# A change to a kernel

A Trainium2 kernel in raw Bass. Each change is traced through the code before it is run; then its result is given, and at the end why.

## The inputs

From the reference program:

~~~python
kernel_name = 'mk_conv_preact_d4_conv_nchw2048_r4_1588b6'
~~~

The reference program's inputs, by name, type and shape:

~~~text
x: float32 [4, 512, 16, 32]
L0_conv_gate_w: float32 [8, 512]
L0_conv_w1: float32 [8, 1024, 512]
L0_conv_w2: float32 [8, 512, 1024]
L0_conv_w3: float32 [8, 1024, 512]
L1_conv_w3: float32 [512, 1, 3]
L1_conv_w7: float32 [512, 1, 7]
L1_conv_w15: float32 [512, 1, 15]
L1_conv_w_mix: float32 [32, 96]
L2_conv_w3: float32 [512, 1, 3]
L2_conv_w7: float32 [512, 1, 7]
L2_conv_w15: float32 [512, 1, 15]
L2_conv_w_mix: float32 [32, 96]
L3_conv_w3: float32 [512, 1, 3]
L3_conv_w7: float32 [512, 1, 7]
L3_conv_w15: float32 [512, 1, 15]
L3_conv_w_mix: float32 [32, 96]
~~~

## The kernel

This version passes the check below. Parts that the changes do not touch are left out, as marked.

~~~python
import concourse.bass as bass
from concourse import mybir
from contextlib import ExitStack
from dataclasses import dataclass
P = 128
BATCH, SEQ, D, F, E = 4, 512, 512, 1024, 8
QUARTERS = SEQ // P
TILES = BATCH * QUARTERS
TOKENS = BATCH * SEQ
TOP_K = 2
KD = D // P
KF = F // P
# ... lines 13 to 15 left out
MAX_BLOCKS = (TOP_K * TOKENS + E * (P - 1)) // P
COLUMNS = MAX_BLOCKS + 3
# ... lines 18 to 27 left out
PAIR = 2
# ... lines 29 to 106 left out
BANKS = 5
# ... lines 108 to 131 left out
        def sem(name):
            return ctx.enter_context(nc.semaphore(name))
# ... lines 134 to 169 left out
def experts_part(nc, block, lasting_ctx, x, gate_wT, w13T, w2T, acc, taps, mixT, filters, lasting):
# ... lines 171 to 179 left out
    with ExitStack() as ctx:
# ... lines 181 to 183 left out
            return ctx.enter_context(nc.psum_tensor(name, shape, f32))
        def sem(name):
            return lasting_ctx.enter_context(nc.semaphore(name))
        front = sb("front", [P, 2 * KD * 2 * F + KD * P], f32r)
        w13_hi, w13_lo = (front[:, n * KD * 2 * F:(n + 1) * KD * 2 * F].rearrange("p (k t n) -> p k t n", k=KD, t=2) for n in range(2))
        xT_hi = front[:, 2 * KD * 2 * F:].rearrange("p (k n) -> p k n", k=KD)
        rows = sb("rows", [P, TILES, D])
        w13_raw = sb("w13_raw", [P, KD, 2, F])
        w2_raw = sb("w2_raw", [P, KF, D])
        w2_hi = sb("w2_hi", [P, KF, D], f32r)
        w2_lo = sb("w2_lo", [P, KF, D], f32r)
        hT_hi = sb("hT_hi", [P, KF, P], f32r)
        hT_lo = sb("hT_lo", [P, KF, P], f32r)
        xT_lo = sb("xT_lo", [P, KD, P], f32r)
        block_row = sb("block_row", [P, D])
        silu = sb("silu", [P, F])
        hidden = sb("hidden", [P, F])
        from_row = sb("from_row", [P, COLUMNS], i32)
        fetch = sb("fetch", [P, 1], i32)
        gate_sb = sb("gate_sb", [P, KD, HD])
        logits_T = sb("logits_T", [P, SEQ])
        pick_expert = sb("pick_expert", [P, E])
        early_w2 = w2_raw[:, :, :].rearrange("p k n -> p (k n)")
        late_rows = rows[:, :, :].rearrange("p i n -> p (i n)")
        filter_sb = late_rows[:, 0:4 * LAGS].rearrange("p (i s n) -> p i s n", i=2, s=2)
        taps_sb = late_rows[:, 4 * LAGS:4 * LAGS + CHUNKS * sum(SCALES)].rearrange("p (c k) -> p c k", c=CHUNKS)
        mix_at = 4 * LAGS + CHUNKS * sum(SCALES)
        mix_sb = late_rows[:, mix_at:mix_at + CHUNKS * 3 * HD].rearrange("p (c s d) -> p c s d", c=CHUNKS, s=3)
        gate_xT = early_w2.rearrange("p (s k n) -> p s k n", s=2, k=KD)
        place = w2_hi[:, :, :].rearrange("p k n -> p (k n)").rearrange("p (j i s) -> p j i s", j=TOP_K, s=P)
        id_block = w2_lo[:, :, :].rearrange("p k n -> p (k n)")[:, 0:TOP_K * TILES * COLUMNS].rearrange(
            "p (j i c) -> p j i c", j=TOP_K, i=TILES)
        at_block = late_rows[:, 0:TOP_K * TILES * COLUMNS].rearrange("p (j i c) -> p j i c", j=TOP_K, i=TILES)
        weight_block = w2_lo[:, :, :].rearrange("p k n -> p (k n)")[:, TOP_K * TILES * COLUMNS:(1 + PARTS_OF_WEIGHT) * TOP_K * TILES * COLUMNS].rearrange(
            "p (j i v c) -> p j i v c", j=TOP_K, i=TILES, v=PARTS_OF_WEIGHT)
        weight_part = sb("weight_part", [P, PARTS_OF_WEIGHT, TOP_K, TILES], f32r)
        pad_row = y_row[:, :]
        row_id = sb("row_id", [P, COLUMNS])
        no_row = sb("no_row", [P, COLUMNS])
        bn = sb("bn", [P, BATCH, QUARTERS, 6])
        mv = sb("mv", [P, BATCH, 2])
        gmv = sb("gmv", [P, BATCH, 2])
        dev = sb("dev", [P, BATCH, 2])
        rstd = sb("rstd", [P, BATCH, 4])
        ids = sb("ids", [P, TILES])
        pad_id = sb("pad_id", [P, 1])
        rev = sb("rev", [P, E])
        thresholds = sb("thresholds", [P, TILES])
        eq, score, pick1, pick2, lg2, mask, slot = (
            hidden[:, n * P:(n + 1) * P].rearrange("p (i e) -> p i e", e=E) for n in range(7))
        both_picks, both_slots = (hidden[:, n * P:(n + 2) * P].rearrange("p (j i e) -> p j i e", j=TOP_K, e=E) for n in (2, 0))
        restart, totals, running = (
            silu[:, n * P:(n + 1) * P].rearrange("p (e i) -> p e i", i=TILES) for n in range(3))
        from_here, ones, slot_row = (silu[:, n * P:(n + 1) * P] for n in range(3, 6))
        best = silu[:, 6 * P:7 * P].rearrange("p (n i) -> p n i", n=8)
        over = silu[:, 7 * P:8 * P].rearrange("p (e n) -> p e n", e=E)
        nblocks = sb("nblocks", [P, 4, E])
        slot_id = sb("slot_id", [P, TOP_K, TILES], i32)
        slot_low = sb("slot_low", [P, TOP_K, TILES])
        slot_base = sb("slot_base", [P, TOP_K, TILES])
        block_row_at = sb("block_row_at", [P, COLUMNS])
        pick_weight = sb("pick_weight", [P, TOP_K, TILES])
        pair_end_ok = lasting.pair_end_ok
        pair_over = sb("pair_over", [1, PAIR, TILES])
        pair_end = sb("pair_end", [1, PAIR])
        xT_ps = ps("xT_ps", [P, 512])
        gate_ps = ps("gate_ps", [P, 2, 512])
        up_ps = ps("up_ps", [P, 2, 512])
        hT_ps = ps("hT_ps", [P, KF, P])
        y_ps = ps("y_ps", [P, 512])
        def logits_bank(b):
            return up_ps[:, 0, :] if b == BATCH - 1 else y_ps
        gate_banks = [gate_ps[:, n, :] for n in range(2)] + [
            hT_ps[:, n * 4:n * 4 + 4, :].rearrange("p k n -> p (k n)") for n in range(2)]
        x_in = [sem(f"x_in{b}") for b in range(BATCH)]
        gate_in = sem("gate_in")
        acc_ready = sem("acc_ready")
        consts = sem("consts")
        pool_step = sem("pool_step")
        d_step = sem("d_step")
        averaged = sem("averaged")
        stat_ps = sem("stat_ps")
        centred = sem("centred")
        rooted = sem("rooted")
        normed = sem("normed")
        gxT_ps = sem("gxT_ps")
        gxT_sb = sem("gxT_sb")
        gate_done = sem("gate_done")
        pick_expert_ok = sem("pick_expert_ok")
        logits_T_ok = sem("logits_T_ok")
        logits = sem("logits")
        ranks = sem("ranks")
        mask_ready = sem("mask_ready")
        gap_ready = sem("gap_ready")
# ... lines 278 to 284 stand in the diff
        route_ok = sem("route_ok")
        fetch_ok = sem("fetch_ok")
        put_ok = sem("put_ok")
        normal_out = sem("normal_out")
        w13_in = [sem(f"w13_in{k}") for k in range(KD)]
        w2_in = [sem(f"w2_in{k}") for k in range(2)]
        w13_hi_ok = sem("w13_hi_ok")
        w2_hi_ok = sem("w2_hi_ok")
        row_in = sem("row_in")
        xT_done = sem("xT_done")
        xT_hi_ok = sem("xT_hi_ok")
        xT_ok = sem("xT_ok")
        silu_ok = sem("silu_ok")
        hidden_ok = sem("hidden_ok")
        hT_done = sem("hT_done")
        hT_hi_ok = sem("hT_hi_ok")
        hT_ok = sem("hT_ok")
        y_ok = sem("y_ok")
        values_ok = sem("values_ok")
        y_free = sem("y_free")
        passed = sem("passed")
        taps_in = sem("taps_in")
        filter_zero = sem("filter_zero")
        product_ok = sem("product_ok")
        filter_hi_ok = sem("filter_hi_ok")
        filter_ok = sem("filter_ok")
        def by_group(q):
            return filters[q, :, q * HD:q * HD + CHUNKS * P // HD * 2 * LAGS].rearrange("r (a n) -> r a n", n=2 * LAGS)
        def load_w13(eng, e, k):
            eng.dma_start(w13_raw[:, k], w13T[bass.ds(e, 1), k].rearrange("o p t n -> (o p) t n"))\
               .then_inc(w13_in[k], 16)
        def load_w2(eng, e, half):
            k = slice(half * KF // 2, (half + 1) * KF // 2)
            eng.dma_start(w2_raw[:, k], w2T[bass.ds(e, 1), :, k].rearrange("o p t n -> (o p) t n"))\
               .then_inc(w2_in[half], 16)
        def all_blocks(eng, new_expert, body, after_first):
            def one_expert(e, first):
                if not isinstance(e, int):
                    new_expert(e, first)
                body(e, first, True)
                after_first(e, first)
                last = last_block_of(eng, table, e)
                with eng.If(last > first):
                    with eng.Fori(first + 1, last + 1) as g:
                        body(e, g, False)
            one_expert(0, 0)
            with eng.Fori(1, E) as e:
                one_expert(e, last_block_of(eng, table, e - 1) + 1)
        @block.sync
        def _(sp):
            for b in range(BATCH):
                sp.dma_start(rows[:, b * QUARTERS:(b + 1) * QUARTERS, 0:D], x_rows[b]).then_inc(x_in[b], 16)
            for k in range(KD):
                load_w13(sp, 0, k)
            for b in range(BATCH):
                sp.wait_ge(normed, b + 1)
                sp.dma_start(normal_rows[b], rows[:, b * QUARTERS:(b + 1) * QUARTERS, 0:D]).then_inc(normal_out, 16)
            sp.wait_ge(normal_out, 16 * BATCH)
            sp.wait_ge(logits, BATCH)
            sp.dma_start(taps_sb, taps).then_inc(taps_in, 16)
            sp.dma_start(mix_sb, mixT).then_inc(taps_in, 16)
            for half in range(2):
                load_w2(sp, 0, half)
            sp.wait_ge(xT_done, 1)
            with sp.Fori(1, E) as e:
                for k in range(KD):
                    sp.wait_ge(w13_ok, (e - 1) * KD + k + 1)
                    if k >= 2:
# ... lines 353 to 364 left out
        def _(pool):
            steps = [0]
            def step(ins):
                steps[0] += 1
                ins.then_inc(pool_step, 1)
                pool.wait_ge(pool_step, steps[0])
# ... lines 371 to 390 left out
            step(nc.gpsimd.iota(ids[:, :].rearrange("p (b q) -> p b q", q=QUARTERS),
                                pattern=[[SEQ, BATCH], [1, QUARTERS]], base=1, channel_multiplier=QUARTERS,
                                allow_small_or_imprecise_dtypes=True))
            step(nc.gpsimd.iota(block_row_at[:, :], pattern=[[P, COLUMNS]], base=0, channel_multiplier=0,
# ... lines 395 to 397 left out
            step(nc.gpsimd.iota(thresholds[:, :], pattern=[[P, TILES]], base=0, channel_multiplier=0,
                                allow_small_or_imprecise_dtypes=True))
            step(nc.gpsimd.memset(thresholds[:, 0:1], -1.0))
            step(nc.gpsimd.iota(slot_row, pattern=[[1, P]], base=0, channel_multiplier=0,
# ... lines 402 to 445 left out
        def _(act):
            act.sem_inc(y_ok, FREE)
            act.dma_start(gate_sb[:, :, :], gate_wT).then_inc(gate_in, 16)
            def root(b):
                act.wait_ge(rooted, 2 * b + 1)
                nc.scalar.activation(rstd[:, b, 1:2], rstd[:, b, 0:1], ACT.Sqrt).then_inc(rooted, 1)
            def copy_gate_xT(b, chunks):
                if b >= 2 and 0 in chunks:
                    act.wait_ge(gate_done, b - 1)
                for k in chunks:
                    act.wait_ge(gxT_ps, KD * b + k + 1)
                    nc.scalar.activation(gate_xT[:, b % 2, k, :], gate_banks[k], ACT.Copy).then_inc(gxT_sb, 1)
            def copy_logits_T(b):
                act.wait_ge(gate_done, b + 1)
                if b:
                    act.wait_ge(logits, b)
                nc.scalar.activation(logits_T[:, :], xT_ps[:, :], ACT.Copy).then_inc(logits_T_ok, 1)
            root(0)
            for b in range(BATCH):
                copy_gate_xT(b, range(KD - 1))
                if b + 1 < BATCH:
                    root(b + 1)
                copy_gate_xT(b, [KD - 1])
                copy_logits_T(b)
            def split_w13(e, g0, chunks=range(KD)):
                for k in chunks:
                    act.wait_ge(w13_in[k], 16 * (e + 1))
                    if not isinstance(e, int):
                        act.wait_ge(up_done, g0 * KD + (k + 1 - KD))
                    nc.scalar.activation(w13_hi[:, k], w13_raw[:, k], ACT.Copy).then_inc(w13_hi_ok, 1)
            split_w13(0, 0, range(2))
            act.wait_ge(gap_ready, 1)
            nc.scalar.activation(best[:, 3, :], best[:, 2, :], ACT.Exp).then_inc(exped, 1)
            def split_w2(e, g0):
                if not isinstance(e, int):
                    act.wait_ge(down_done, g0 + FREE)
                for half in range(2):
                    act.wait_ge(w2_in[half], 16 * (e + 1))
                    k = slice(half * KF // 2, (half + 1) * KF // 2)
                    nc.scalar.activation(w2_hi[:, k], w2_raw[:, k], ACT.Copy).then_inc(w2_hi_ok, 1)
            def after_first(e, g0):
                split_w2(e, g0)
                if not isinstance(e, int):
                    for i in range(2):
                        act.wait_ge(product_ok, e * 2 + (i - 1))
                        nc.scalar.activation(filter_sb[:, i, 0].bitcast(f32r), filter_sb[:, i, 1], ACT.Copy).then_inc(filter_hi_ok, 1)
            def xT_high(g):
                act.wait_ge(xT_done, g + 1)
                nc.scalar.activation(xT_hi[:, :, :].rearrange("p a n -> p (a n)"), xT_ps[:, :], ACT.Copy).then_inc(xT_hi_ok, 1)
            def hT_high(g):
                act.wait_ge(hT_done, g + 1)
                act.wait_ge(down_done, g + FREE)
                nc.scalar.activation(hT_hi[:, :, :], hT_ps[:, :, :], ACT.Copy).then_inc(hT_hi_ok, 1)
            def weigh_y(g):
                act.wait_ge(down_done, g + 1 + FREE)
                act.wait_ge(y_free, g + 1)
                nc.scalar.activation(y_row[:, :], y_ps[:, :], ACT.Copy,
                                     scale=row_value[:, bass.ds(g + 1, 1)]).then_inc(y_ok, 1)
            def body(e, g, first):
                if not isinstance(g, int):
                    with act.If(g > 1):
                        weigh_y(g - 2)
                    hT_high(g - 1)
                act.wait_ge(up_done, KD * (g + 1))
                if not isinstance(g, int):
                    act.wait_ge(hidden_ok, g)
                nc.scalar.activation(silu[:, :].rearrange("p (a n) -> p a n", a=2), gate_ps[:, :, :], ACT.Silu).then_inc(silu_ok, 1)
                xT_high(g + 1)
# ... lines 514 to 519 stand in the diff
                                     lasting.whole[:, None, 0:HD].to_broadcast([P, LAGS // HD, HD]), ACT.Copy, scale=0.0).then_inc(filter_zero, 1)
            act.wait_ge(table_ready, 1)
            xT_high(0)
            all_blocks(act, split_w13, body, after_first)
            g = last_block_of(act, table, E - 1)
            weigh_y(g - 1)
            hT_high(g)
            weigh_y(g)
        @block.vector
        def _(dve):
            steps = [0]
            def step(ins):
                steps[0] += 1
                ins.then_inc(d_step, 1)
                dve.wait_ge(d_step, steps[0])
            def flush():
                dve.wait_ge(d_step, steps[0])
            def count(ins):
                steps[0] += 1
                ins.then_inc(d_step, 1)
            def lane_sums(b, quarters):
                dve.wait_ge(x_in[b], 16)
                for q in quarters:
                    count(nc.vector.bn_stats(bn[:, b, q, :], rows[:, b * QUARTERS + q, 0:D]))
            def lane_averages(b):
                flush()
                nc.vector.bn_aggr(mv[:, b, :], bn[:, b, :, :].rearrange("p q s -> p (q s)")).then_inc(averaged, 1)
            def deviation(b):
                dve.wait_ge(stat_ps, 2 * b + 1)
                step(nc.vector.tensor_copy(gmv[:, b, :], up_ps[:, 0, 2 * b:2 * b + 2]))
                step(nc.vector.tensor_scalar(dev[:, b, 0:1], mv[:, b, 0:1], gmv[:, b, 0:1], None, ALU.subtract))
                nc.vector.tensor_tensor(dev[:, b, 1:2], dev[:, b, 0:1], dev[:, b, 0:1], ALU.mult).then_inc(centred, 1)
            def variance(b):
                dve.wait_ge(stat_ps, 2 * b + 2)
                nc.vector.tensor_scalar(rstd[:, b, 0:1], up_ps[:, 1, b:b + 1], gmv[:, b, 1:2], EPS, ALU.add, ALU.add).then_inc(rooted, 1)
            def normalise(b):
                dve.wait_ge(rooted, 2 * b + 2)
                step(nc.vector.reciprocal(rstd[:, b, 2:3], rstd[:, b, 1:2]))
                r = rows[:, b * QUARTERS:(b + 1) * QUARTERS, 0:D]
                nc.vector.tensor_scalar(r, r, gmv[:, b, 0:1], rstd[:, b, 2:3], ALU.subtract, ALU.mult).then_inc(normed, 1)
            dve.sem_inc(filters_out, FILTERS_FREE)
            early, late = range(QUARTERS // 2), range(QUARTERS // 2, QUARTERS)
            dve.wait_ge(consts, 1)
            nc.vector.tensor_reduce(pick_expert[:, :], ident[:, :].rearrange("p (k e) -> p e k", k=KD)[:, 0:E, :], axis=AX.X, op=ALU.add).then_inc(pick_expert_ok, 1)
            lane_sums(0, early)
            lane_sums(0, late)
            lane_averages(0)
            lane_sums(1, early)
            deviation(0)
            lane_sums(1, late)
            lane_averages(1)
            for b in range(2, BATCH):
                variance(b - 2)
                lane_sums(b, early)
                deviation(b - 1)
                normalise(b - 2)
                lane_sums(b, late)
                lane_averages(b)
            variance(BATCH - 2)
            deviation(BATCH - 1)
            normalise(BATCH - 2)
            variance(BATCH - 1)
            normalise(BATCH - 1)
            dve.wait_ge(consts, 3)
            def pick(source, top, which, onehot, t):
                bc = [P, t.stop - t.start, E]
                step(nc.vector.tensor_reduce(best[:, top, t], source[:, t], axis=AX.X, op=ALU.max))
                step(nc.vector.tensor_tensor(eq[:, t, :], source[:, t], best[:, top, t, None].to_broadcast(bc), ALU.is_equal))
# ... lines 588 to 594 stand in the diff
                pick(lg, 0, 6, pick1, t)
                step(nc.vector.scalar_tensor_tensor(lg2[:, t, :], pick1[:, t, :], LOW, lg[:, t], ALU.mult, ALU.add))
                pick(lg2, 1, 7, pick2, t)
                nc.vector.tensor_tensor(mask[:, t, :], pick1[:, t, :], pick2[:, t, :], ALU.add).then_inc(mask_ready, 1)
            nc.vector.tensor_tensor(best[:, 2, :], best[:, 1, :], best[:, 0, :], ALU.subtract).then_inc(gap_ready, 1)
            def weigh_picks():
                dve.wait_ge(exped, 1)
                step(nc.vector.tensor_scalar(best[:, 4, :], best[:, 3, :], 1.0, None, ALU.add))
                step(nc.vector.reciprocal(best[:, 5, :], best[:, 4, :]))
                step(nc.vector.tensor_tensor(pick_weight[:, 1, :], best[:, 3, :], best[:, 5, :], ALU.mult))
                step(nc.vector.tensor_copy(pick_weight[:, 0, :], best[:, 5, :]))
                step(nc.vector.tensor_copy(weight_part[:, 0], pick_weight[:, :, :]))
                count(nc.vector.tensor_tensor(weight_part[:, 1], pick_weight[:, :, :], weight_part[:, 0].bitcast(f32), ALU.subtract))
            dve.wait_ge(ranks, 2)
            step(nc.vector.tensor_copy(totals[:, :, :], hT_ps[:, 4, :].rearrange("p (i e) -> p e i", e=E)))
            step(nc.vector.tensor_tensor_scan(running[:, :, :].rearrange("p e i -> p (e i)"),
                                              restart[:, :, :].rearrange("p e i -> p (e i)"),
                                              totals[:, :, :].rearrange("p e i -> p (e i)"), 0.0, ALU.mult, ALU.add))
            step(nc.vector.tensor_tensor(over[:, :, :], running[:, :, TILES - 1:TILES].to_broadcast([P, E, TILES]),
                                         thresholds[:, None, :].to_broadcast([P, E, TILES]), ALU.is_gt))
            step(nc.vector.tensor_reduce(nblocks[:, 0, :], over[:, :, :], axis=AX.X, op=ALU.add))
            step(nc.vector.tensor_tensor_scan(nblocks[:, 1, :], ones[:, 0:E], nblocks[:, 0, :], 0.0, ALU.mult, ALU.add))
            step(nc.vector.tensor_tensor(nblocks[:, 2, :], nblocks[:, 1, :], nblocks[:, 0, :], ALU.subtract))
            nc.vector.tensor_scalar(table[0:1, 0:E], nblocks[0:1, 1, :], 1.0, None, ALU.subtract).then_inc(table_ready, 1)
            for b in range(PAIR):
                end = (b + 1) * QUARTERS
                count(nc.vector.tensor_scalar(pair_over[0:1, b, :], thresholds[0:1, :], running[0:1, E - 1, end - 1:end], None, ALU.is_lt))
            step(nc.vector.tensor_scalar(nblocks[:, 3, :], nblocks[:, 2, :], float(P), None, ALU.mult))
            step(nc.vector.tensor_tensor(running[:, :, :], running[:, :, :], nblocks[:, 3, :, None].to_broadcast([P, E, TILES]), ALU.add))
            step(nc.vector.tensor_tensor(slot[:, :, :], running[:, :, :].rearrange("p e i -> p i e"),
                                         hT_ps[:, 0, :].rearrange("p (i e) -> p i e", e=E), ALU.subtract))
            step(nc.vector.tensor_tensor(both_slots, slot[:, None, :, :].to_broadcast([P, TOP_K, TILES, E]), both_picks, ALU.mult))
            step(nc.vector.tensor_reduce(best[:, 6:8, :], both_slots, axis=AX.X, op=ALU.add))
            step(nc.vector.tensor_copy(slot_id[:, :, :], best[:, 6:8, :]))
            step(nc.vector.tensor_scalar(slot_id[:, :, :], slot_id[:, :, :], P - 1, None, ALU.bitwise_and))
            step(nc.vector.tensor_copy(slot_low[:, :, :], slot_id[:, :, :]))
# ... lines 631 to 646 stand in the diff
                                                weight_part[:, v, j, :, None].bitcast(f32).to_broadcast(wide),
                                                ALU.mult).then_inc(weight_block_ok, 1)
            def take_ids():
                dve.wait_ge(ids_done, 1)
                step(nc.vector.tensor_copy(row_id[:, :], hT_ps[:, 1, 0:COLUMNS]))
                step(nc.vector.tensor_scalar(from_row[:, :], row_id[:, :], -1.0, 0.0, ALU.add, ALU.max))
                dve.sem_inc(route_ok, 1)
            def take_targets():
                step(nc.vector.tensor_scalar(no_row[:, :], row_id[:, :], 0.0, None, ALU.is_equal))
                step(nc.vector.tensor_scalar(no_row[:, :], no_row[:, :], pad_id[:, :], None, ALU.mult))
                count(nc.vector.scalar_tensor_tensor(to_row[:, 1:1 + COLUMNS], row_id[:, :], -1.0, no_row[:, :], ALU.add, ALU.add))
            def take_pair_end():
                step(nc.vector.tensor_reduce(pair_end[0:1, :], pair_over[0:1, :, :], axis=AX.X, op=ALU.add))
                step(nc.vector.tensor_scalar(pair_end[0:1, :], pair_end[0:1, :], nblocks[0:1, 2, E - 1:E], None, ALU.add))
                nc.vector.tensor_scalar(table[0:1, E:E + PAIR], pair_end[0:1, :], 1.0, 16.0, ALU.add, ALU.mult).then_inc(pair_end_ok, 1)
            def take_weights():
                dve.wait_ge(values_done, 1)
                step(nc.vector.tensor_copy(row_value[:, 1:1 + COLUMNS], y_ps[:, 0:COLUMNS]))
                nc.vector.tensor_tensor(row_value[:, 1:1 + COLUMNS], row_value[:, 1:1 + COLUMNS],
                                        y_ps[:, COLUMNS:2 * COLUMNS], ALU.add).then_inc(values_ok, 1)
            def split_w13(e, g0, chunks=range(KD)):
                for k in chunks:
                    dve.wait_ge(w13_hi_ok, KD * e + (k + 1))
                    nc.vector.tensor_tensor(w13_lo[:, k], w13_raw[:, k], w13_hi[:, k].bitcast(f32),
                                            ALU.subtract).then_inc(w13_ok, 1)
            def split_w2(e, g0):
                for half in range(2):
                    dve.wait_ge(w2_hi_ok, 2 * e + (half + 1))
                    k = slice(half * KF // 2, (half + 1) * KF // 2)
                    nc.vector.tensor_tensor(w2_lo[:, k], w2_raw[:, k], w2_hi[:, k].bitcast(f32),
                                            ALU.subtract).then_inc(w2_ok, 1)
            def after_first(e, g0):
                if isinstance(e, int):
                    split_w2(e, g0)
                    dve.wait_ge(taps_in, 32)
                    dve.wait_ge(filter_zero, 2)
                    return
                dve.wait_ge(filters_out, e * 128 + (FILTERS_FREE - 128))
                for i in range(2):
                    c = bass.ds(e * 2 + (i - 2), 1)
                    tap = 0
                    for s, k in enumerate(SCALES):
                        at = SCALE_AT[s] + (QUARTERS - 1) * HD
                        last = nc.vector.tensor_tensor(
                            filter_sb[:, i, 1, at:at + k * HD].rearrange("p (k d) -> p k d", d=HD),
                            taps_sb[:, c, tap:tap + k].rearrange("p o k -> p (o k)")[:, :, None].to_broadcast([P, k, HD]),
                            mix_sb[:, c, s, :].to_broadcast([P, k, HD]), ALU.mult)
                        tap += k
                    last.then_inc(product_ok, 1)
                split_w2(e, g0)
                for i in range(2):
                    dve.wait_ge(filter_hi_ok, e * 2 + (i - 1))
                    nc.vector.tensor_tensor(filter_sb[:, i, 1].bitcast(f32r), filter_sb[:, i, 1], filter_sb[:, i, 0],
                                            ALU.subtract).then_inc(filter_ok, 1)
            def xT_low(g):
                dve.wait_ge(xT_hi_ok, g + 1)
                nc.vector.tensor_tensor(xT_lo[:, :, :].rearrange("p a n -> p (a n)"), xT_ps[:, :],
                                        xT_hi[:, :, :].rearrange("p a n -> p (a n)").bitcast(f32), ALU.subtract).then_inc(xT_ok, 1)
            def hT_low(g):
                dve.wait_ge(hT_hi_ok, g + 1)
                nc.vector.tensor_tensor(hT_lo[:, :, :], hT_ps[:, :, :], hT_hi[:, :, :].bitcast(f32),
                                        ALU.subtract).then_inc(hT_ok, 1)
            def body(e, g, first):
                if not isinstance(g, int):
                    hT_low(g - 1)
                dve.wait_ge(silu_ok, g + 1)
                if not isinstance(g, int):
                    dve.wait_ge(hT_done, g)
                nc.vector.tensor_tensor(hidden[:, :].rearrange("p (a n) -> p a n", a=2),
                                        silu[:, :].rearrange("p (a n) -> p a n", a=2), up_ps[:, :, :],
                                        ALU.mult).then_inc(hidden_ok, 1)
                xT_low(g + 1)
                if isinstance(g, int):
                    take_weights()
            take_ids()
            take_targets()
            weigh_picks()
            split_w13(0, 0, [0])
            xT_low(0)
            split_w13(0, 0, [1, 2, 3])
            expand_weights()
            take_pair_end()
            all_blocks(dve, split_w13, body, after_first)
            hT_low(last_block_of(dve, table, E - 1))
        @block.tensor
        def _(pe):
            pe.sem_inc(down_done, FREE)
            pe.wait_ge(pool_step, 5)
            def keep_clock(n):
                pe.wait_ge(w13_in[0], 16)
                for _ in range(n):
                    nc.tensor.matmul(gate_ps[:, 0, :], ident[:, :], w13_raw[:, 0, 0, 0:512], start=True, stop=True)
            def group_means(b):
                pe.wait_ge(averaged, b + 1)
                nc.tensor.matmul(up_ps[:, 0, 2 * b:2 * b + 2], group_mean[:, :], mv[:, b, :], start=True, stop=True).then_inc(stat_ps, 1)
            def group_deviation(b):
                pe.wait_ge(centred, b + 1)
                nc.tensor.matmul(up_ps[:, 1, b:b + 1], group_mean[:, :], dev[:, b, 1:2], start=True, stop=True).then_inc(stat_ps, 1)
            def transpose_batch(b, chunks):
                pe.wait_ge(normed, b + 1)
                for k in chunks:
                    if b:
                        pe.wait_ge(gxT_sb, KD * (b - 1) + k + 1)
                    for q in range(QUARTERS):
                        last = nc.tensor.transpose(gate_banks[k][:, q * P:(q + 1) * P],
                                                   rows[:, b * QUARTERS + q, k * P:(k + 1) * P], ident[:, :])
                    last.then_inc(gxT_ps, 1)
            def gate_product(b, chunks):
                if b and 0 in chunks:
                    pe.wait_ge(logits_T_ok, b)
                for k in chunks:
                    pe.wait_ge(gxT_sb, KD * b + k + 1)
                    last = nc.tensor.matmul(xT_ps[k * HD:(k + 1) * HD, :], gate_sb[:, k, :], gate_xT[:, b % 2, k, :], start=True, stop=True)
                if KD - 1 in chunks:
                    last.then_inc(gate_done, 1)
            def transpose_logits(b):
                pe.wait_ge(logits_T_ok, b + 1)
                pe.wait_ge(pick_expert_ok, 1)
                for q in range(QUARTERS):
                    i = b * QUARTERS + q
                    last = nc.tensor.matmul(logits_bank(b)[:, i * E:(i + 1) * E], logits_T[:, q * P:(q + 1) * P], pick_expert[:, :], start=True, stop=True)
                last.then_inc(logits, 1)
            group_means(0)
            group_deviation(0)
            group_means(1)
            pe.wait_ge(gate_in, 16)
            for b in range(BATCH):
                if b + 1 < BATCH:
                    group_deviation(b + 1)
                transpose_batch(b, range(KD))
                if b + 2 < BATCH:
                    group_means(b + 2)
                if b:
                    transpose_logits(b - 1)
# ... lines 781 to 795 stand in the diff
            def find_weights(j):
                pe.wait_ge(weight_block_ok, PARTS_OF_WEIGHT * (j + 1))
                for i in range(TILES):
                    last = nc.tensor.matmul(y_ps[:, 0:PARTS_OF_WEIGHT * COLUMNS], place[:, j, i, :],
                                            weight_block[:, j, i].rearrange("p v c -> p (v c)"),
                                            start=(j == 0 and i == 0), stop=(j == TOP_K - 1 and i == TILES - 1))
                return last
            def next_rows(g):
                pe.wait_ge(row_in, 16 * (g + 1))
                for k in range(KD):
                    last = nc.tensor.transpose(xT_ps[:, k * P:(k + 1) * P], block_row[:, k * P:(k + 1) * P], ident[:, :])
                last.then_inc(xT_done, 1)
            def down(g, w2_count):
                pe.wait_ge(y_ok, g + FREE)
                pe.wait_ge(w2_ok, w2_count)
                pe.wait_ge(hT_hi_ok, g + 1)
                for k in range(KF):
                    for b in (w2_hi, w2_lo):
                        nc.tensor.matmul(y_ps[:, :], hT_hi[:, k, :], b[:, k, :], start=(k == 0 and b is w2_hi), stop=False)
                pe.wait_ge(hT_ok, g + 1)
                for k in range(KF):
                    last = nc.tensor.matmul(y_ps[:, :], hT_lo[:, k, :], w2_hi[:, k, :], start=False, stop=(k == KF - 1))
                last.then_inc(down_done, 1)
            def body(e, g, first):
                pe.wait_ge(xT_ok, g + 1)
                for k in range(KD):
                    pe.wait_ge(w13_ok, KD * e + (k + 1))
                    for a, b in ((xT_hi, w13_hi), (xT_hi, w13_lo), (xT_lo, w13_hi)):
                        for t, o in ((0, gate_ps), (1, up_ps)):
                            for n in range(2):
                                last = nc.tensor.matmul(o[:, n, :], a[:, k, :], b[:, k, t, n * 512:(n + 1) * 512],
                                                        start=(k == 0 and a is xT_hi and b is w13_hi),
                                                        stop=(k == KD - 1 and a is xT_lo))
                    last.then_inc(up_done, 1)
                next_rows(g + 1)
                if isinstance(g, int):
                    find_weights(0)
                    find_weights(1).then_inc(values_done, 1)
                else:
                    down(g - 1, 2 * e if first else 2 * e + 2)
                pe.wait_ge(hidden_ok, g + 1)
                for k in range(KF):
                    last = nc.tensor.transpose(hT_ps[:, k, :], hidden[:, k * P:(k + 1) * P], ident[:, :])
                last.then_inc(hT_done, 1)
            keep_clock(10)
            find_rows(0)
            keep_clock(2)
            find_rows(1).then_inc(ids_done, 1)
            keep_clock(4)
            pe.wait_ge(table_ready, 1)
            next_rows(0)
            all_blocks(pe, lambda e, g: None, body, lambda e, g: None)
            down(last_block_of(pe, table, E - 1), 2 * E)
def conv_part(nc, block, lasting_ctx, acc, out, filters, lasting):
    f32, f32r = mybir.dt.float32, mybir.dt.float32r
    ALU, ACT, AX = mybir.AluOpType, mybir.ActivationFunctionType, mybir.AxisListType
    ident, group_mean, whole, filters_out, table = lasting.ident, lasting.group_mean, lasting.whole, lasting.filters_out, lasting.table
    acc_rows = acc[0:TOKENS, :].rearrange("(b p q) n -> b p q n", p=P, q=QUARTERS)
    out_rows = out.rearrange("b (p q) h w -> b p q (h w)", q=QUARTERS)
    phase_rows = filters.rearrange("q r n -> (q r) n")
    begin = (QUARTERS - 1) * HD
    filter_rows = phase_rows[:, begin:begin + CHUNKS * P // HD * 2 * LAGS].rearrange("p (j n) -> p j n", n=LAGS)
    with ExitStack() as ctx:
        def sb(name, shape, dt=f32):
            return ctx.enter_context(nc.sbuf_tensor(name, shape, dt))
        def ps(name, shape):
            return ctx.enter_context(nc.psum_tensor(name, shape, f32))
        def sem(name):
            return lasting_ctx.enter_context(nc.semaphore(name))
# ... lines 865 to 921 left out
        def over_spans(t, pair):
            n = SPANS if pair is None else SPANS // 2
            return t[:, spans(pair), None].to_broadcast([P, n, SPAN])
# ... lines 925 to 943 left out
        def _(sp):
            def load_rows(b):
                sp.dma_start(rowed[:, b], acc_rows[b]).then_inc(rows_in[b], 16)
            def load_filters(i):
# ... lines 948 to 950 left out
                for s, j0, n, taken, count in head_runs(h):
                    at, width = (RING_PLACE[h] + taken) * 2 * P, count * P
# ... lines 953 to 955 left out
                for half, m in zip((1, 0), head_shared(h)):
                    s, j, count = head_parts(h)[m]
                    begin = SCALE_AT[s] + count * P
# ... lines 959 to 961 left out
                s, j, count = head_parts(h)[head_single(h)]
                begin = SCALE_AT[s] + count * P
# ... lines 964 to 1031 left out
        def _(act):
# ... lines 1033 to 1035 left out
            def take_stream(i):
                j, pair = PIECES[i]
                act.wait_ge(turned, i + 1)
                nc.scalar.activation(stream[:, j, columns(pair)], turn_ps[i % 2][:, columns(pair)], ACT.Copy).then_inc(streamed, 1)
            def high(l, i):
# ... lines 1041 to 1045 left out
                nc.scalar.activation(split_of(j, 0, pair), by_batch(scaled[n % SCALED][:, columns(pair)], pair), ACT.Copy).then_inc(high_ok, 1)
# ... lines 1047 to 1055 left out
            def place(n):
# ... lines 1057 to 1094 left out
            for n in range((LAYERS - 1) * LAYER_TASKS, LAYERS * LAYER_TASKS):
                place(n)
        @block.vector
        def _(dve):
# ... lines 1099 to 1104 left out
            def lane_centre(b):
# ... lines 1106 to 1111 left out
                nc.vector.tensor_tensor(lane_dev2[:, n:n + 1], lane_dev[:, n:n + 1], lane_dev[:, n:n + 1], ALU.mult).then_inc(lane_step, 1)
# ... lines 1113 to 1127 left out
            def norm_first(i):
# ... lines 1129 to 1133 left out
                nc.vector.tensor_tensor(by_span(scaled[i % SCALED][:, columns(pair)]), by_span(stream[:, j, columns(pair)]),
                                        over_spans(rstd, pair), ALU.mult).then_inc(normed, 1)
            def norm(l, i):
# ... lines 1137 to 1144 left out
                nc.vector.tensor_tensor(t, t, over_spans(rstd, pair), ALU.mult).then_inc(normed, 1)
# ... lines 1146 to 1173 left out
            def stats_begin(l, pair):
# ... lines 1175 to 1179 left out
                nc.vector.tensor_tensor(msq[:, g], mean[:, g], mean[:, g], ALU.mult).then_inc(stat_step, 1)
# ... lines 1181 to 1266 left out
        def _(pe):
# ... lines 1268 to 1274 left out
            def spread_lanes(pair):
                pe.wait_ge(lane_step, LANE_STEPS * (pair + 1))
                for b in batches(pair):
                    at = slice(b * P // SPAN, (b + 1) * P // SPAN)
                    ins = nc.tensor.matmul(stat_ps[:, 0, 1, at], lane_rstd[:, b:b + 1].to_broadcast([P, P]), ident[:, 0:P:SPAN], start=True, stop=True)
# ... lines 1280 to 1307 left out
            def head(n):
# ... lines 1309 to 1315 left out
                place = head_ps[n % BANKS][:, columns(pair)]
                if pair is None:
                    place = place.rearrange("p (a n) -> p a n", a=PAIR)
                at = RING_PLACE[h]
                for u, (s, j, count) in enumerate(head_parts(h)):
# ... lines 1321 to 1323 left out
                    for a in range(count):
                        kernel_hi, kernel_lo = (ring[:, (2 * at + part * count + a) * P:(2 * at + part * count + a + 1) * P]
# ... lines 1326 to 1329 left out
                        nc.tensor.matmul(place, kernel_hi, x_hi, start=(u == 0 and a == 0), stop=False)
                        nc.tensor.matmul(place, kernel_lo, x_hi, start=False, stop=False)
                        if a == 0:
                            pe.wait_ge(low_ok, piece)
                        nc.tensor.matmul(place, kernel_hi, x_lo, start=False, stop=False)
                    at += count
# ... lines 1336 to 1340 left out
                nc.tensor.matmul(place, kernel_hi, x_hi, start=False, stop=False)
                nc.tensor.matmul(place, kernel_lo, x_hi, start=False, stop=False)
                nc.tensor.matmul(place, kernel_hi, x_lo, start=False, stop=False)
# ... lines 1344 to 1348 left out
                nc.tensor.matmul(place, kernel_hi, x_both, start=False, stop=False)
                last = nc.tensor.matmul(place, kernel_lo, x_both, start=False, stop=True)
# ... lines 1351 to 1421 left out
~~~

## The check

Each version is built for the chip and then run in the instruction-level simulator with its race detector on. The run must end, and the outputs must be finite and agree with the reference within bounds. A version can fail by a data race, a semaphore race, a deadlock, NaN or inf, wrong values, a read of memory that it has not written, or a refusal by the build. The simulator fills memory that was never written with NaN and refuses most reads of bytes that still belong to an earlier tile.

## Change 1, to the kernel above

~~~diff
--- before.py
+++ after.py
@@ -278,7 +278,9 @@
         exped = sem("exped")
         table_ready = sem("table_ready")
         place_ok = sem("place_ok")
+        at_block_ok = sem("at_block_ok")
         id_block_ok = sem("id_block_ok")
+        first_ids_ok = sem("first_ids_ok")
         weight_block_ok = sem("weight_block_ok")
         ids_done = sem("ids_done")
         values_done = sem("values_done")
@@ -514,6 +516,10 @@
                 if isinstance(g, int):
                     act.wait_ge(values_ok, 1)
             split_w13(0, 0, range(2, KD))
+            act.wait_ge(at_block_ok, 1)
+            act.wait_ge(pool_step, 7)
+            for i in range(TILES):
+                nc.scalar.activation(id_block[:, 0, i, :], at_block[:, 0, i, :], ACT.Copy, scale=ids[:, i:i + 1]).then_inc(first_ids_ok, 1)
             act.wait_ge(normal_out, 16 * BATCH)
             for i in range(2):
                 nc.scalar.activation(filter_sb[:, i, 1].rearrange("p (a d) -> p a d", d=HD),
@@ -588,7 +594,7 @@
                 step(nc.vector.tensor_tensor(score[:, t, :], eq[:, t, :], rev[:, None, :].to_broadcast(bc), ALU.mult))
                 step(nc.vector.tensor_reduce(best[:, which, t], score[:, t, :], axis=AX.X, op=ALU.max))
                 step(nc.vector.tensor_tensor(onehot[:, t], score[:, t, :], best[:, which, t, None].to_broadcast(bc), ALU.is_equal))
-            for first_batch, end_batch in ((0, BATCH - 1), (BATCH - 1, BATCH)):
+            for first_batch, end_batch in ((0, 2), (2, 3), (3, BATCH)):
                 dve.wait_ge(logits, end_batch)
                 t = slice(first_batch * QUARTERS, end_batch * QUARTERS)
                 lg = logits_bank(first_batch)[:, 0:TILES * E].rearrange("p (i e) -> p i e", e=E)
@@ -631,16 +637,24 @@
             step(nc.vector.tensor_tensor(slot_base[:, :, :], best[:, 6:8, :], slot_low[:, :, :], ALU.subtract))
             wide = [P, TILES, COLUMNS]
             dve.wait_ge(normal_out, 16 * BATCH)
-            for j in range(TOP_K):
-                count(nc.vector.tensor_tensor(at_block[:, j], block_row_at[:, None, :].to_broadcast(wide),
-                                              slot_base[:, j, :, None].to_broadcast(wide), ALU.is_equal))
-                nc.vector.tensor_tensor(place[:, j], slot_row[:, None, :].to_broadcast([P, TILES, P]),
-                                        slot_low[:, j, :, None].to_broadcast([P, TILES, P]), ALU.is_equal).then_inc(place_ok, 1)
-                flush()
-                nc.vector.tensor_tensor(id_block[:, j], at_block[:, j], ids[:, :, None].to_broadcast(wide),
-                                        ALU.mult).then_inc(id_block_ok, 1)
+            def block_onehots(j):
+                nc.vector.tensor_tensor(at_block[:, j], block_row_at[:, None, :].to_broadcast(wide),
+                                        slot_base[:, j, :, None].to_broadcast(wide), ALU.is_equal).then_inc(at_block_ok, 1)
+            def slot_onehots(j, tiles):
+                n = len(tiles)
+                nc.vector.tensor_tensor(place[:, j, tiles.start:tiles.stop], slot_row[:, None, :].to_broadcast([P, n, P]),
+                                        slot_low[:, j, tiles.start:tiles.stop, None].to_broadcast([P, n, P]), ALU.is_equal).then_inc(place_ok, 1)
+            block_onehots(0)
+            block_onehots(1)
+            slot_onehots(0, range(TILES))
+            dve.wait_ge(at_block_ok, 2)
+            nc.vector.tensor_tensor(id_block[:, 1], at_block[:, 1], ids[:, :, None].to_broadcast(wide),
+                                    ALU.mult).then_inc(id_block_ok, 1)
+            slot_onehots(1, range(TILES // 2))
+            slot_onehots(1, range(TILES // 2, TILES))
             def expand_weights():
                 flush()
+                dve.wait_ge(at_block_ok, 2)
                 for j in range(TOP_K):
                     for v in range(PARTS_OF_WEIGHT):
                         nc.vector.tensor_tensor(weight_block[:, j, :, v, :], at_block[:, j],
@@ -781,15 +795,19 @@
                 gate_product(b, range(KD))
             transpose_logits(BATCH - 1)
             keep_clock(3)
-            pe.wait_ge(mask_ready, 2)
+            pe.wait_ge(mask_ready, 3)
             pe.wait_ge(consts, 2)
             pe.wait_ge(pool_step, 7)
             nc.tensor.matmul(hT_ps[:, 0, :], from_here, mask[:, :, :].rearrange("p i e -> p (i e)"), start=True, stop=True).then_inc(ranks, 1)
             nc.tensor.matmul(hT_ps[:, 4, :], ones, mask[:, :, :].rearrange("p i e -> p (i e)"), start=True, stop=True).then_inc(ranks, 1)
             def find_rows(j):
-                pe.wait_ge(place_ok, j + 1)
-                pe.wait_ge(id_block_ok, j + 1)
+                if j == 0:
+                    pe.wait_ge(first_ids_ok, TILES)
+                else:
+                    pe.wait_ge(id_block_ok, 1)
                 for i in range(TILES):
+                    if i % (TILES // 2) == 0:
+                        pe.wait_ge(place_ok, j + 1 + (1 if j and i else 0))
                     last = nc.tensor.matmul(hT_ps[:, 1, 0:COLUMNS], place[:, j, i, :], id_block[:, j, i, :],
                                             start=(j == 0 and i == 0), stop=(j == TOP_K - 1 and i == TILES - 1))
                 return last
~~~

### Trace

1. Hunks in order.
- Semaphores: adds `at_block_ok` and `first_ids_ok`.
- ACT: after `split_w13(0, 0, range(2, KD))`, waits `at_block_ok` 1 and `pool_step` 7, then issues 16 activations from `at_block[:, 0, i]` to `id_block[:, 0, i]`, scaled by `ids[:, i:i+1]`.
- DVE pick loop: batch groups (0,3),(3,4) become (0,2),(2,3),(3,4). It touches `y_ps`, `up_ps[:, 0]`, `logits` and `mask_ready`.
- DVE one-hots: both `at_block` halves come first, then `place[:, 0]`, `id_block[:, 1]`, and `place[:, 1]` in two halves. `expand_weights` gains a wait.
- PE: `mask_ready` wait 3; `find_rows` takes new waits.

2. Semaphore counts. `at_block_ok` gets two increments, both from DVE, and is waited at 1 (ACT) and 2 (DVE, twice). `first_ids_ok` gets TILES = 16 from ACT and is waited at 16. `id_block_ok` gets one and is waited at 1. `place_ok` gets three. In `find_rows(0)`, i=0 waits 1 and i=8 waits 1. In `find_rows(1)`, i=0 waits 2 and i=8 waits 1+1+1 = 3. Each has a single producing engine, and the Trainium skill says the VectorE and ScalarE queues are strict FIFO. `mask_ready` gets three increments for a wait of 3. All agree.

3. Is the new ACT operand legal? `nc.scalar.activation(id_block[:, 0, i, :], at_block[:, 0, i, :], ACT.Copy, scale=ids[:, i:i + 1])` has an SBUF source and destination, 42 elements each (MAX_BLOCKS = 5112 // 128 = 39, COLUMNS = 42), and a [P,1] scale. The engine takes per-partition pointer scale operands, so this is legal. The output is f32r through `w2_lo`, as the later matmul needs. The product is 0 or an id of at most 2048, the same value as DVE's multiply.

4. Is `ids` written before ACT reads it? The iota's step number depends on left-out lines. However, `at_block_ok` is incremented by a DVE instruction that follows `dve.wait_ge(consts, 3)` and `dve.wait_ge(ranks, 2)`, the waits which ordered DVE's own read of `ids` before. ACT inherits them through `act.wait_ge(at_block_ok, 1)`. Closed.

5. Can ACT's zeroing of `filter_sb[:, i, 1]` reach `at_block`, which is `late_rows[:, 0:1344]`? The zeroed parts begin at LAGS, and LAGS is left out. The zeroing already ran after `normal_out` alone, beside DVE's writes and reads of `at_block`. It now runs later, after ACT's own reads, so the change adds no overlap. `filter_sb[:, i, 0]` is written only after `product_ok`, which DVE raises after `expand_weights`.

6. Is `id_block` overwritten early? It is columns 0..1343 of `w2_lo`; `weight_block` starts at 1344 and ends at 4032 of 4096. DVE's `split_w2` rewrites `w2_lo` in `after_first(0)`, well after `take_ids` waited `ids_done`, which follows all `find_rows` reads. ACT's `split_w2` of `w2_hi` (holding `place`) follows `act.wait_ge(values_ok, 1)` in the first body, so it follows `find_weights`. Closed.

7. Is there a cycle? ACT waits for `at_block_ok`. DVE reaches it needing `ranks` from PE and `normal_out` from SP; neither needs ACT's new instructions. The `w13_hi_ok` increments come before the new waits, and `exped` precedes them too. PE waits `first_ids_ok`, and DVE's `take_ids` then waits PE. No cycle.

8. Same-engine ordering on DVE. `slot_base` and `slot_low` are produced by `step`, which waits. `id_block[:, 1]` reads `at_block[:, 1]` after `dve.wait_ge(at_block_ok, 2)`. `expand_weights` flushes for `weight_part` and waits `at_block_ok` 2 in place of the lost `count`. The removed `flush()` therefore leaves no read uncovered.

9. The pick groups. `logits_bank(b)` is `y_ps` for b = 0, 1, 2 and `up_ps[:, 0, :]` for b = 3. `y_ps` is [P, 512] fp32, 2 KiB per partition, one bank.
- First trip now: `dve.wait_ge(logits, 2)`, t = 0..8, reading `y_ps` columns 0..63 in `tensor_reduce`, `is_equal` and the `scalar_tensor_tensor` on `lg[:, t]`.
- Second: `logits` 3, t = 8..12, `y_ps` columns 64..95.
- Third: `logits` 4, t = 12..16, `up_ps[:, 0, 96:128]`.
The bytes of each trip are complete when its wait passes.

10. Does PE still write the `y_ps` bank during the first trip? `transpose_logits(2)` runs in PE's b = 3 iteration and writes `logits_bank(2)[:, i * E:(i + 1) * E]` for i = 8..11, which is `y_ps` columns 64..95, all 128 partitions. The value logits = 2 comes from `transpose_logits(1)`, in the b = 2 iteration. So the DVE wait can pass before the b = 3 write to the same bank.

11. Does anything order that write after DVE's reads? In b = 3, PE waits `normed` 4, `gxT_sb` for batch 2, then `logits_T_ok` 3. `normed` 4 comes from `normalise(3)`, before the pick loop in DVE's program. `logits_T_ok` 3 comes from ACT's `copy_logits_T(2)`, which waits `gate_done` 3 and `logits` 2. `pick_expert_ok` was raised at the start. The first DVE signal after any pick read is `mask_ready`, and PE first waits on that after `transpose_logits(BATCH - 1)`. In the other direction DVE waits only logits 2, not 3. Nothing orders the two.

12. Do disjoint columns make this safe? The Trainium skill's PSUM page says TensorE writing and VectorE reading one bank and quadrant collide even at different addresses, that hardware does not arbitrate, and that guarding must be by bank and quadrant. All four quadrants are shared here. The earlier grouping had DVE wait for logits 3 before touching `y_ps`, when no logits write to that bank remained, while batch 3 went to another bank. The split (0, 2) removes exactly that separation.

13. Is the overlap plausible in time? Both sides are released around `normed` 4: DVE begins 8-tile picks with several waited steps, and PE does 16 transposes and then four matmuls into `y_ps`. DVE might finish its direct reads first, but no wait ensures it. The second trip has no such trouble: after logits 3, the later writes go to `up_ps[:, 0]` until `find_weights`, which follows the picks through `weight_block_ok`.

14. Weighing. The ACT share of `id_block` was the riskiest-looking addition, and `act.wait_ge(at_block_ok, 1)` with `first_ids_ok` closes it. The one fault found is the unordered access to the `y_ps` bank by DVE pick reads at logits 2 and PE's `transpose_logits(2)`. It is a missing ordering on every schedule, though the bytes differ, so it shows if the detector judges by bank. The forecast is a data race by PSUM bank conflict.

Verdict before the run: it fails with a data race (chance of passing: 17 in 100).

### Result

The version failed with a data race.

~~~text
PsumBankConflict: PSUM bank conflict (core 0): PE WRITE(y_ps) and the earlier DVE READ(y_ps) both use PSUM bank 7, partitions 0-31, and nothing orders them: the earlier instruction is DVE instruction #47 and engine PE is only synchronized with DVE instructions through #45.
Prior Instruction I-885 : DVE TensorTensor wait:S[d_step]>=29 out=[dt.float32@hidden_set:[[1024, 128], [1, 64]]] in=[dt.float32@y_ps_set:[[512, 128], [1, 64]], dt.float32@silu_set+768:[[1024, 128], [1, 8], [0, 8]]] op=AluOpType.is_equal  update:S[d_step]++1
Current Instruction I-1437 :  PE Matmult wait:S[pick_expert_ok]>=1 out=[dt.float32@y_ps_set+64:[[512, 128], [1, 8]]] in=[dt.float32@pick_expert_set:[[8, 128], [1, 8]], dt.float32@logits_T_set:[[512, 128], [1, 128]]] start_tensor_calc=True stop_tensor_calc=True tile_size=(128, 128) tile_position=(0, 0) 
~~~

## Trying a fix

Steps 10 to 12 found it: I-1437 writes y_ps+64, batch 2's logits, in bank 7 while I-885, DVE #47, reads y_ps columns 0 to 63 at logits 2; PE knows only #45. The new (0, 2) group needs batch 2 in another bank.

~~~diff
--- before.py
+++ after.py
@@ -253,5 +253,5 @@
         y_ps = ps("y_ps", [P, 512])
         def logits_bank(b):
-            return up_ps[:, 0, :] if b == BATCH - 1 else y_ps
+            return (y_ps, y_ps, up_ps[:, 1, :], up_ps[:, 0, :])[b]
         gate_banks = [gate_ps[:, n, :] for n in range(2)] + [
             hT_ps[:, n * 4:n * 4 + 4, :].rearrange("p k n -> p (k n)") for n in range(2)]
~~~

The three pick groups now use y_ps, up_ps[:, 1] and up_ps[:, 0], so each later logits write misses the bank being read. The new risk is statistics in up_ps[:, 1]: the last, from group_deviation(3), is read by variance(3) before normed 4, which PE awaits before transpose_logits(2). No count or space changes. Expert matmuls reach up_ps only after the picks. A fault in the new id_block handshake could still have been hidden. Chance of passing: 90 in 100.

The patched version passed the check.

The run confirms that the check accepts all three pick groups with batch 2's logits in `up_ps[:, 1]`, and the id handshake that the forecast left open; the patched version was not run on a chip. The patch cures the fault and adds no wait, so the early group at `logits` 2 stays whole. It gives up no part of the change. Another bank is not the only remedy, though: a PE wait for `mask_ready` 1 before `transpose_logits(2)` would also order the write after the reads, but it was not tried.

## Why change 1 failed

The deciding rule comes from the Trainium skill's PSUM page, and the check judges the same way: accesses by two engines to one PSUM bank and quadrant must be ordered, even where the columns are disjoint.

In the kernel before the change, the group `(0, BATCH - 1)` waited for three `logits` increments, so no logits write to `y_ps` remained when the picks read it.

On a chip, the skill page says a TensorE write and a VectorE read that coincide in one bank and quadrant raise `PSUM_COLLISION` and may corrupt the read. Whether they would coincide here was not run.

The trace in hindsight. The forecast of the trace was right. Steps 9 to 12 decided it, and they hold: the read allowed at `logits` 2, the batch 2 write to the same bank, no signal between them, and the bank rule.

One sentence of step 11 is too broad: the pick steps already raise `d_step` before `mask_ready`. In the printed lines only DVE waits on `d_step`, so it does not order PE, and the conclusion of the step stands.

Step 4 rested on left-out Pool lines, and step 5 on the left-out LAGS; the patched version passed with both unchanged. The failing run settles step 14's doubt whether the detector judges by bank.

To carry over. When a consumer's wait on a shared PSUM tile is lowered so that it starts earlier, check that every later TensorE write to that bank and quadrant is ordered after its reads, even where the columns are disjoint.
